# A change to a kernel

A Trainium2 kernel in raw Bass. Each change is traced through the code before it is run; then its result is given, and at the end why.

## The inputs

From the reference program:

~~~python
kernel_name = 'mk_early_fusion_d1_tok_img1024_r4_a0cbe5'
~~~

The reference program's inputs, by name, type and shape:

~~~text
x: float32 [4, 512, 256, 4]
txt: float32 [4, 32, 256]
L0_tok_weight: float32 [256, 4]
L0_tok_weighted_sum: float32 [256, 256]
L0_attn_Wq: float32 [256, 256]
L0_attn_Wk: float32 [256, 256]
L0_attn_Wv: float32 [256, 256]
L0_attn_Wg1: float32 [256, 16]
L0_attn_Wg2: float32 [16, 256]
L0_attn_bg2: float32 [256]
L0_attn_Wg: float32 [256, 256]
L0_attn_g_norm_w: float32 [16]
L0_attn_Wo: float32 [256, 256]
L0_ffn_Wr: float32 [256, 8]
L0_ffn_W1: float32 [8, 256, 1024]
L0_ffn_W3: float32 [8, 256, 1024]
L0_ffn_W2: float32 [8, 1024, 256]
~~~

## The kernel

This version passes the check below. Parts that the changes do not touch are left out, as marked.

~~~python
from contextlib import ExitStack
import numpy as np
import concourse.bass as bass
from concourse import mybir
F32 = mybir.dt.float32
F32R = mybir.dt.float32r
I32 = mybir.dt.int32
ALU = mybir.AluOpType
ACT = mybir.ActivationFunctionType
AX = mybir.AxisListType
P = 128
B, S, D, TX = 4, 512, 256, 32
DP = 4
L = S + TX
# ... lines 15 to 17 left out
DT = D // P
H, HD = 16, 16
CH = [P] * (S // P) + [TX]
NC = len(CH)
ST = [P * c for c in range(NC)]
LP = P * NC
NW = L // 2
EPS = 1e-5
GLN = 16.0
QSCALE = HD ** -0.5
E, FF, TOPK = 8, 1024, 2
CAP = -(-T * TOPK * 5 // (4 * E))
# ... lines 30 to 44 left out
BODY = [
    ("hold_residual",), ("load_x", 0), ("load_x", 1), ("load_txt",),
    ("decay_proj", 0, 0), ("decay_proj", 0, 1), ("decay_proj", 1, 0), ("decay_proj", 1, 1),
# ... lines 48 to 58 stand in the diff
    ("x_turn", 3, 1), ("ln1_apply", 1), ("ln1_stats", 2), ("ln1_rsqrt", 2), ("attn_out", 0), ("ln2_stats", 0),
    ("scores", 3), ("state", 2), ("head_norm", 1), ("mix", 2), ("k_turn", 3), ("ln2_rsqrt", 0), ("embed", 3),
    ("ln1_apply", 2), ("ln1_stats", 3), ("ln1_rsqrt", 3), ("attn_out", 1), ("ln2_stats", 1), ("ln2_apply", 0),
# ... lines 62 to 70 left out
FOR_NEXT = {"load_x", "load_txt", "x_turn", "embed", "ln1_stats", "ln1_rsqrt", "ln1_apply", "xn_turn"}
LAST = [s for s in BODY if s[0] not in FOR_NEXT]
CW = CAP // 2
TILES = [(h * CW + r, min(P, CW - r)) for h in range(2) for r in range(0, CW, P)]
NT = len(TILES)
HALF = FT // 2
# ... lines 77 to 95 left out
EXPERT_AHEAD = [("load_w13", 0)] + [("w13_split", f) for f in range(HALF)] + [("load_w13", 1)] + \
# ... lines 97 to 102 left out
LAST = LAST[:_at] + [EXPERT_AHEAD[0]] + LAST[_at:]
# ... lines 104 to 108 left out
BANK = {}
for _s in BODY:
    if _s[0] in PROJ:
        BANK[_s] = _n % 4
        _n += 1
for _c in range(NC):
# ... lines 115 to 120 left out
    BANK["router", _c] = 7
    BANK["embed", _c] = (7, 5)[_c % 2]
    BANK["xn_turn", _c] = (5, 7)[_c % 2]
# ... lines 124 to 129 stand in the diff
READER = {
# ... lines 131 to 137 stand in the diff
    "x_turn": {"pe": 1, "act": 1, "dve": 1}, "embed": {"pe": 1, "act": 1},
    "ln1_stats": {"dve": 1}, "ln1_rsqrt": {"act": 1}, "ln1_apply": {"dve": 1},
    "xn_turn": {"pe": 1, "act": 1, "dve": 1},
# ... lines 141 to 147 stand in the diff
    "ln2_stats": {"dve": 1}, "ln2_rsqrt": {"act": 1}, "ln2_apply": {"dve": 1, "sp": 16},
    "xn2_turn": {"pe": 1, "act": 1}, "router": {"pe": 1, "dve": 1},
    "top2": {"dve": 1}, "gate_exp": {"act": 1}, "rank": {"pe": 1}, "slots": {"dve": 1},
# ... lines 151 to 160 left out
    return sum(s[0] == kind for s in steps)
class Walk:
    def __init__(self, steps, i, prologue, body):
# ... lines 164 to 170 stand in the diff
        return [BANK[step]] if step in BANK else []
    def times(self, step, back=0):
        of_kind = [s for s in (self.prologue if self.i is None else self.body) if s[0] == step[0]]
# ... lines 174 to 176 left out
        per, before = count_of(self.body, step[0]), count_of(self.prologue, step[0])
# ... lines 178 to 189 left out
def image(steps, b):
    return Walk(steps, b, PROLOGUE, BODY)
def expert(steps, e):
    return Walk(steps, e, EXPERT_PROLOGUE, EXPERT)
def fusion_kernel(nc, x, txt, tok_weight, tok_sum, wq, wk, wv, wg1, wg2, bg2, wg, g_norm, wo, wr, w1, w3, w2, out,
                  slot_table, xn_rows):
    ctx = ExitStack()
    with ctx:
        def sb(name, shape, dt=F32):
            return ctx.enter_context(nc.sbuf_tensor("sb_" + name, shape, dt))
        def sem(name):
            return ctx.enter_context(nc.semaphore(name))
# ... lines 202 to 205 left out
        at = [0]
# ... lines 207 to 216 left out
        w5 = rc(5, 2, DT, D)
        xn_hi, xn_lo = rc(DT, LP), rc(DT, LP)
        q_hi, q_lo = rc(DT, 2, LP), rc(DT, 2, LP)
        k_hi, k_lo = rc(DT, LP), rc(DT, LP)
        at[0] = 0
        w13 = rc(FT, 2, 2, DT, P)
        w2s = rc(FT, 2, D)
        at[0] = 2 * 2 * KT * P + 2 * KT * D + 5 * 2 * DT * D
# ... lines 225 to 230 left out
        zq = sb("zq", [P, DT, L])
        gk = sb("gk", [P, DT, L])
        dec = sb("dec", [P, DT, L])
        gate = sb("gate", [P, DT, L])
        vp = sb("vp", [P, NC, 8, 3, HD])
# ... lines 236 to 241 stand in the diff
        og = sb("og", [P, 2, DT, P])
        xn2 = sb("xn2", [P, NC, D])
        x2t = sb("x2t", [P, 2, DT, P])
        raw13 = sb("raw13", [P, 2048])
        raw2 = sb("raw2", [P, 1024])
        wo_sb = sb("wo", [P, DT, D])
        wr_sb = sb("wr", [P, DT, E])
        ident = sb("ident", [P, P])
        upper = sb("upper", [P, P])
        strict = sb("strict", [P, P])
        ones = sb("ones", [P, P])
        blocks = sb("blocks", [P, 8, HD])
        evenodd = sb("evenodd", [P, 2])
        tokw = sb("tokw", [P, DT, DP])
        bias = sb("bias", [P, DT])
# ... lines 257 to 279 left out
        att_flat = att[:, :, :, :, :].rearrange("p r j n t -> p (r j n t)")
        xe = att_flat[:, 0:NT * D].rearrange("p (n d) -> p n d", n=NT)
        ye = att_flat[:, NT * D:2 * NT * D].rearrange("p (n d) -> p n d", n=NT)
        gate_flat = gate[:, :, :].rearrange("p h t -> p (h t)")
        dec_flat = dec[:, :, :].rearrange("p h t -> p (h t)")
        g_index = sb("g_index", [P, NT, 2])
# ... lines 286 to 299 stand in the diff
            key = (who, step if step in moved and who in ("sp", "pool") else step[0])
            if img.waited.get(key, -2 * len(late)) >= mark:
                return
            img.waited[key] = mark
            if step in moved and who in ("sp", "pool"):
                unit = 16 * TRANSFERS.get(step[0], 1)
                if img.i is not None:
                    eng.wait_ge(moved[step], (img.i - back + 2) * unit)
                elif not back:
                    eng.wait_ge(moved[step], unit)
                return
            n = img.times(step, back)
            if n is not None:
                eng.wait_ge(done[who, step[0]], n * PARTS[step[0]][who])
        def finish(ins, who, step):
            if step in moved and who in ("sp", "pool"):
                ins.then_inc(moved[step], 16)
            else:
                ins.then_inc(done[who, step[0]], PARTS[step[0]][who])
        class Chain:
            def __init__(self, who, eng):
                self.who, self.eng, self.base, self.n = who, eng, 0, 0
            def __call__(self, ins):
                self.n += 1
                ins.then_inc(chain[self.who], 1)
                self.eng.wait_ge(chain[self.who], self.base + self.n)
            def start(self, base):
                self.base, self.n = base, 0
        def settle(eng):
            eng.sem_inc(ready["settled"], 1)
        def first_wait_credit(eng, who):
            if who == "sp":
                for step, s in moved.items():
                    if step not in PROLOGUE + EXPERT_PROLOGUE:
                        eng.sem_inc(s, 16 * TRANSFERS.get(step[0], 1))
            for (e, k), s in done.items():
                if e == who and not count_of(PROLOGUE + EXPERT_PROLOGUE, k):
                    eng.sem_inc(s, count_of(BODY + EXPERT, k))
        def images(eng, walk, chained=None, per=0):
            walk(image(PROLOGUE, None))
            start = chained.base + chained.n if chained else 0
            with eng.Fori(0, B - 1) as b:
                if chained:
                    chained.start(b * per + start)
# ... lines 344 to 349 left out
        def bank_free(pe, img, step):
            for bank in img.banks(step):
                other, back = img.before_in_bank(step, bank)
                if other == ("rank",):
                    wait(pe, "dve", img, ("slots",), back)
                elif other is not None:
                    wait(pe, READER[other[0]], img, other, back)
        def experts(eng, walk):
            walk(expert(EXPERT_FIRST, None))
            with eng.Fori(0, E - 1) as e:
                walk(expert(EXPERT, e))
            walk(expert(LAST_EXPERT, E - 1))
        def attention_over(eng):
# ... lines 363 to 368 stand in the diff
        CHN = S // P
        @block.sync
        def _(sp):
# ... lines 372 to 374 left out
            def load(dst, src, scattered=False):
                nonlocal loads
                sp.dma_start(dst, src, allow_slow_non_contiguous=scattered).then_inc(w_in, 16)
# ... lines 378 to 382 left out
            def expert_step(ex, s):
                kind, a = s[0], s[1:]
                this = 0 if ex.i is None else ex.i
                nxt = 0 if ex.i is None else ex.i + 1
                if kind == "load_w13":
# ... lines 388 to 393 stand in the diff
                        sp.dma_start(raw[:, w, :, :], w13_in[w][nxt, :, :, cols]).then_inc(moved[s], 16)
                elif kind == "load_w2":
                    prev = ("w2_split", FT - 1 if a[0] == 0 else HALF - 1)
# ... lines 397 to 400 left out
                elif kind in ("load_gather_index", "load_scatter_index"):
# ... lines 402 to 405 left out
                    else:
                        wait(sp, "pool", ex, ("scattered",), 1)
                        wait(sp, "dve", ex, ("down", NT - 1), 1)
                    dst = g_index if gathers else s_index
                    for h in range(2):
                        base = (nxt if gathers else this) * CAP + h * CW
# ... lines 412 to 415 left out
                        if CW % P:
                            sp.dma_start(dst[0:CW % P, h * NT // 2 + n, :],
                                         table[bass.ds(base + n * P, CW % P), :]).then_inc(moved[s], 16)
# ... lines 419 to 433 left out
                        finish(sp.dma_start(x_in[:, c % 2, :], x_tiles[nxt * CHN + c, :, :]), "sp", s)
# ... lines 435 to 477 left out
        def _(pool):
# ... lines 479 to 493 left out
            pool.affine_select(out=blocks[:, :, :], in_=blocks[:, :, :], compare_op=ALU.is_ge, fill=0.0,
                               base=HD - 1, pattern=[[HD, P // HD], [0, HD]], channel_multiplier=-1).then_inc(made, 1)
# ... lines 496 to 510 left out
            pool.affine_select(out=valid[:, :], in_=valid[:, :], compare_op=ALU.is_gt, fill=0.0,
                               base=TX + (NC - 1) * P, pattern=[[-P, NC]], channel_multiplier=-1).then_inc(made, 1)
# ... lines 513 to 518 left out
            def expert_step(ex, s):
                kind, a = s[0], s[1:]
                if kind == "w13_split":
# ... lines 522 to 524 left out
                    cols = slice(f % HALF * P, (f % HALF + 1) * P)
# ... lines 526 to 534 left out
                elif kind == "gather":
                    n = a[0]
                    wait(pool, "sp", ex, ("load_gather_index",))
                    wait(pool, "pe", ex, ("xe_turn", n), 1)
# ... lines 539 to 543 left out
                elif kind == "scatter":
                    n = a[0]
                    wait(pool, "dve", ex, ("down", n))
                    r = TILES[n][1]
                    settle(pool)
                    pool.indirect_dma_start(
                        out_rows, bass.IndirectOffsetOnAxis(ap=s_index[0:r, n, 0:1].bitcast(I32), axis=0),
                        ye[0:r, n, :], None, compute_op=ALU.add).then_inc(ready["rows_added"], 16)
                elif kind == "scattered":
                    pool.wait_ge(ready["rows_added"], (ex.i + 1) * (16 * NT))
                    pool.sem_inc(done["pool", "scattered"], 1)
# ... lines 555 to 558 left out
            def steps(img):
                for s in img.steps:
# ... lines 561 to 564 left out
                    if kind == "hold_residual":
                        wait(pool, "dve", img, ("ln1_apply", 4), 1)
                        wait(pool, "act", img, ("embed", 3), 1)
                        for c in range(NC):
# ... lines 569 to 575 stand in the diff
                        wait(pool, "act", img, s)
                        wait(pool, "dve", img, ("k_proj", hf, 1))
                        wait(pool, "pe", img, ("scores", 4), 1)
                        finish(pool.tensor_tensor(k_lo[:, hf, 0:L], gk[:, hf, :],
                                                  k_hi[:, hf, 0:L].bitcast(F32), ALU.subtract), "pool", s)
                    elif kind == "table_scatter":
                        wait(pool, "dve", img, ("slots",))
                        settle(pool)
                        for c in range(NC):
                            for k in range(2):
                                pool.indirect_dma_start(
                                    slot_table, bass.IndirectOffsetOnAxis(ap=slot_of[0:CH[c], k, c:c + 1], axis=0),
                                    rows[0:CH[c], k, c, :], None).then_inc(ready["table_rows_out"], 16)
                        pool.wait_ge(ready["table_rows_out"], (img.i + 1) * (16 * 2 * NC))
                        pool.sem_inc(done["pool", "table_scatter"], 1)
            pool.wait_ge(ready["table_out"], 17)
            images(pool, steps)
            attention_over(pool)
            for c in range(NC):
                wait(pool, "sp", image(LAST, B - 1), ("ln2_apply", c))
                wait(pool, "sp", image(LAST, B - 1), ("attn_out", c))
            pool.wait_ge(ready["zero_rows_out"], 32)
            experts(pool, expert_steps)
        @block.scalar
        def _(act):
# ... lines 601 to 622 left out
            def expert_step(ex, s):
                kind, a = s[0], s[1:]
                if kind == "w13_split":
# ... lines 626 to 632 left out
                    cols = slice(f % HALF * P, (f % HALF + 1) * P)
# ... lines 634 to 665 left out
            def steps(img):
                act.preload_act_table_set("natural_log_exp_and_others")
                for s in img.steps:
# ... lines 669 to 698 left out
                    elif kind == "decay_proj":
# ... lines 700 to 703 left out
                        wait(act, "act", img, ("qk_split", 1), 1)
                        finish(act.activation(zq[:, hf, n * NW:(n + 1) * NW], ps[BANK[s]][:, 0:NW], ACT.Identity,
                                              bias=bias[:, hf:hf + 1]), "act", s)
# ... lines 707 to 711 left out
                    elif kind == "decay_exp":
                        hf = a[0]
                        wait(act, "dve", img, ("decay_sum", hf))
                        wait(act, "dve", img, ("state", 3), 1)
                        act.activation(dec[:, hf, :], gk[:, hf, :], ACT.Exp, scale=1.0 / GLN)
                        finish(act.activation(gk[:, hf, :], gk[:, hf, :], ACT.Exp, scale=-1.0 / GLN), "act", s)
                    elif kind == "v_proj":
# ... lines 719 to 721 left out
                        wait(act, "pe", img, ("mix", c), 1)
# ... lines 723 to 725 left out
                    elif kind == "gate_proj":
                        hf, n = a
                        wait(act, "pe", img, s)
                        wait(act, "dve", img, ("mix", 4), 1)
# ... lines 730 to 732 left out
                    elif kind == "qk_split":
                        hf = a[0]
                        wait(act, "dve", img, ("q_proj", hf, 1))
                        wait(act, "dve", img, ("k_proj", hf, 1))
                        wait(act, "pe", img, ("scores", 4), 1)
# ... lines 738 to 743 stand in the diff
                        prev = ("state", c - 2) if c >= 2 else ("state", c + 2)
                        wait(act, "pe", img, prev, 0 if c >= 2 else 1)
                        finish(act.activation(kt[:, c % 2, :], ps[BANK[s]][:, 0:D], ACT.Copy), "act", s)
# ... lines 747 to 759 left out
                    elif kind == "xn2_turn":
# ... lines 761 to 763 left out
                        wait(act, "pe", img, ("router", c - 2) if c >= 2 else ("router", 4), 0 if c >= 2 else 1)
# ... lines 765 to 772 left out
            attention_over(act)
            experts(act, expert_steps)
        @block.vector
# ... lines 776 to 781 stand in the diff
            dve.tensor_reduce(evenodd[:, 1:2], blocks[:, 1:8:2, 0:1], AX.XY, ALU.add).then_inc(ready["product_made"], 1)
            for hf in range(DT):
                dve.tensor_tensor(
                    prod[:, hf, :].rearrange("p (i d) -> p i d", d=DP),
                    xn[:, hf, :].rearrange("p (i a) -> p i a", a=1).to_broadcast([P, D, DP]),
                    tokw[:, hf:hf + 1, :].to_broadcast([P, D, DP]), ALU.mult).then_inc(ready["product_made"], 1)
# ... lines 788 to 790 left out
            dve.tensor_copy(tinit[:, :, 0].bitcast(I32), tinit[:, :, 0]).then_inc(ready["table_out"], 1)
            for n in range(4):
                dve.wait_ge(ready["split_hi_made"], n + 1)
                dve.tensor_tensor(w5[:, n + 1, 1, :, :], raw13[:, n * 512:(n + 1) * 512].rearrange("p (h o) -> p h o", h=DT),
                                  w5[:, n + 1, 0, :, :].bitcast(F32), ALU.subtract).then_inc(ready["split_lo_made"], 1)
            for n in range(4):
                dve.wait_ge(ready["we_hi_made"], n + 1)
                dve.tensor_tensor(we_lo[:, 2 * n:2 * n + 2, :], ps[n][:, :].rearrange("p (k o) -> p k o", k=2),
                                  we_hi[:, 2 * n:2 * n + 2, :].bitcast(F32), ALU.subtract).then_inc(ready["we_lo_made"], 1)
            dve.wait_ge(ready["split_hi_made"], 5)
            dve.tensor_tensor(w5[:, 0, 1, :, :], ps[5][:, :].rearrange("p (h o) -> p h o", h=DT),
                              w5[:, 0, 0, :, :].bitcast(F32), ALU.subtract).then_inc(ready["split_lo_made"], 1)
# ... lines 803 to 817 left out
            def expert_step(ex, s):
# ... lines 819 to 826 left out
                elif kind == "up":
# ... lines 828 to 830 left out
                    cols = slice(h * CW, (h + 1) * CW)
                    finish(dve.tensor_tensor(dec_flat[:, cols], ps[2 * h + 1][:, 0:CW], gate_flat[:, cols], ALU.mult),
                           "dve", s)
                elif kind == "h_split":
                    f, h = a
                    wait(dve, "act", ex, s)
                    cols = slice(h * CW, (h + 1) * CW)
# ... lines 838 to 851 left out
            def steps(img):
                for s in img.steps:
# ... lines 854 to 878 left out
                    elif kind == "ln2_apply":
                        c = a[0]
                        wait(dve, "act", img, ("ln2_rsqrt", c))
                        wait(dve, "pe", img, ("xn2_turn", c), 1)
# ... lines 883 to 891 left out
                    elif kind == "decay_abs":
# ... lines 893 to 895 left out
                        wait(dve, "act", img, ("qk_split", 1), 1)
                        wait(dve, "pool", img, ("qk_split", 1), 1)
                        finish(dve.scalar_tensor_tensor(gk[:, hf, :], zq[:, hf, :], -1.0, zq[:, hf, :],
                                                        ALU.mult, ALU.min), "dve", s)
                    elif kind == "decay_sum":
                        hf = a[0]
                        wait(dve, "act", img, ("decay_log", hf))
                        link(dve.scalar_tensor_tensor(zq[:, hf, :], zq[:, hf, :], 0.0, gk[:, hf, :],
# ... lines 904 to 912 stand in the diff
                        wait(dve, "pe", img, s)
                        wait(dve, "act", img, ("decay_exp", hf))
                        finish(dve.scalar_tensor_tensor(zq[:, hf, w], ps[BANK[s]][:, 0:NW], QSCALE, dec[:, hf, w],
                                                        ALU.mult, ALU.mult), "dve", s)
                    elif kind == "k_proj":
# ... lines 918 to 920 left out
                        wait(dve, "act", img, ("decay_exp", hf))
# ... lines 922 to 930 left out
                    elif kind == "scores":
# ... lines 932 to 934 left out
                        wait(dve, "pe", img, ("mix", c - 2) if c >= 2 else ("mix", 4), 0 if c >= 2 else 1)
# ... lines 936 to 941 left out
                    elif kind == "state":
                        c = a[0]
                        wait(dve, "pe", img, s)
                        if c >= 1:
# ... lines 946 to 963 stand in the diff
                        r = CH[c]
                        wait(dve, "act", img, s)
# ... lines 966 to 971 left out
                    elif kind == "head_norm":
# ... lines 973 to 975 left out
                        wait(dve, "dve", img, ("mix", c))
                        finish(dve.tensor_tensor(og[:, c % 2, :, 0:r], og[:, c % 2, :, 0:r],
                                                 rs[:, 0:DT * r].rearrange("p (h t) -> p h t", h=DT), ALU.mult), "dve", s)
                    elif kind == "attn_out":
# ... lines 980 to 982 left out
                        wait(dve, "pool", img, ("hold_residual",))
# ... lines 984 to 991 left out
                    elif kind == "top2":
                        wait(dve, "dve", img, ("router", 4))
                        wait(dve, "dve", img, ("slots",), 1)
                        wait(dve, "pe", img, ("rank",), 1)
# ... lines 996 to 1020 left out
                    elif kind == "slots":
# ... lines 1022 to 1030 left out
                        rank = ps[BANK["rank",]][:, 0:NC * E].rearrange("p (c e) -> p c e", c=NC)
# ... lines 1032 to 1052 left out
        def _(pe):
# ... lines 1054 to 1074 left out
            def three(out_ap, pairs):
                n = 3 * len(pairs)
                i = 0
                for (a_hi, a_lo), (b_hi, b_lo) in pairs:
                    for lhs, rhs in ((a_hi, b_hi), (a_hi, b_lo), (a_lo, b_hi)):
                        ins = pe.matmul(out_ap, lhs, rhs, start=(i == 0), stop=(i == n - 1))
                        i += 1
                return ins
            ahead = expert(EXPERT_AHEAD, None)
            def expert_step(ex, s):
# ... lines 1085 to 1094 left out
                elif kind == "up":
                    f, h = a
                    wait(pe, "pool", ex, ("w13_split", f), 1)
                    wait(pe, "dve", ex, ("xe_turn", (h + 1) * NT // 2 - 1), 1)
                    cols = slice(h * CW, (h + 1) * CW)
# ... lines 1100 to 1121 left out
            def steps(img):
                for s in img.steps:
                    kind, a = s[0], s[1:]
# ... lines 1125 to 1131 stand in the diff
                        c, q = a
                        wait(pe, "sp", img, ("load_x", c))
                        for j in range(4):
# ... lines 1135 to 1137 left out
                    elif kind == "embed":
                        c = a[0]
                        wait(pe, "dve", img, ("x_turn", c, 1))
# ... lines 1141 to 1152 left out
                    elif kind in ("decay_proj", "q_proj", "k_proj", "gate_proj"):
# ... lines 1154 to 1158 left out
                        finish(three(bank[:, 0:NW], [((w5[:, w, 0, k, o], w5[:, w, 1, k, o]),
                                                      (xn_hi[:, k, t], xn_lo[:, k, t])) for k in range(DT)]), "pe", s)
                    elif kind == "v_proj":
                        c = a[0]
# ... lines 1163 to 1172 stand in the diff
                            for n, (kk, qq) in enumerate(((k_hi, q_hi), (k_hi, q_lo), (k_lo, q_hi))):
                                for j in range(4):
                                    rows_j = slice(32 * j, 32 * j + 32)
# ... lines 1176 to 1193 left out
                    elif kind == "mix":
                        c = a[0]
                        r = CH[c]
                        wait(pe, "dve", img, ("scores", c))
                        if c:
# ... lines 1199 to 1213 stand in the diff
                        w = DT * CH[c]
                        wait(pe, "act", img, ("mix", c))
                        finish(pe.matmul(bank[:, 0:w], blocks[:, :, :].rearrange("p n v -> p (n v)"), sq[:, c % 2, 0:w],
# ... lines 1217 to 1225 left out
                    elif kind == "xn2_turn":
                        c = a[0]
                        r = CH[c]
                        wait(pe, "dve", img, ("ln2_apply", c))
# ... lines 1230 to 1234 left out
                    elif kind == "router":
                        c = a[0]
                        r = CH[c]
                        wait(pe, "act", img, ("xn2_turn", c))
# ... lines 1239 to 1242 left out
                    elif kind == "rank":
                        wait(pe, "dve", img, ("top2",))
                        for c in range(NC):
# ... lines 1246 to 1248 left out
                            ins = pe.matmul(bank[0:r, c * E:(c + 1) * E], ones[:, 0:r], cum[:, c, :],
                                            start=False, stop=True)
                        finish(ins, "pe", s)
# ... lines 1252 to 1261 stand in the diff
def build(nc, args, out):
    slot_table = nc.dram_tensor("slot_table", (TABLE, 2), F32).ap()
    xn_rows = nc.dram_tensor("xn_rows", (T + SPARE, D), F32).ap()
# ... lines 1265 to 1278 left out
~~~

## The check

Each version is built for the chip and then run in the instruction-level simulator with its race detector on. The run must end, and the outputs must be finite and agree with the reference within bounds. A version can fail by a data race, a semaphore race, a deadlock, NaN or inf, wrong values, a read of memory that it has not written, or a refusal by the build. The simulator fills memory that was never written with NaN and refuses most reads of bytes that still belong to an earlier tile.

## Change 1, to the kernel above

~~~diff
--- before.py
+++ after.py
@@ -48,11 +48,11 @@
     ("decay_abs", 0), ("v_proj", 0), ("v_proj", 1), ("decay_log", 0), ("decay_abs", 1), ("v_proj", 2),
     ("decay_log", 1), ("decay_sum", 0), ("v_proj", 3), ("v_proj", 4), ("decay_exp", 0),
     ("x_turn", 0, 0), ("x_turn", 0, 1), ("load_x", 2), ("decay_sum", 1), ("decay_exp", 1),
-    ("x_turn", 1, 0), ("x_turn", 1, 1), ("load_x", 3), ("embed", 0),
+    ("x_turn", 1, 0), ("x_turn", 1, 1), ("load_x", 3), ("range",), ("embed", 0), ("range_sum",),
     ("q_proj", 0, 0), ("q_proj", 0, 1), ("k_proj", 0, 0), ("k_proj", 0, 1), ("qk_split", 0),
     ("q_proj", 1, 0), ("q_proj", 1, 1), ("k_proj", 1, 0), ("k_proj", 1, 1), ("qk_split", 1),
     ("gate_proj", 0, 0), ("gate_proj", 0, 1), ("gate_proj", 1, 0), ("gate_proj", 1, 1),
-    ("embed", 1), ("ln1_stats", 0),
+    ("embed", 1), ("ln1_stats", 0), ("exact",),
     ("scores", 0), ("k_turn", 0), ("x_turn", 2, 0), ("x_turn", 2, 1), ("ln1_rsqrt", 0), ("ln1_stats", 1),
     ("scores", 1), ("state", 0), ("mix", 0), ("k_turn", 1), ("ln1_rsqrt", 1), ("ln1_apply", 0), ("embed", 2),
     ("scores", 2), ("state", 1), ("head_norm", 0), ("mix", 1), ("k_turn", 2), ("x_turn", 3, 0),
@@ -124,6 +124,7 @@
     for _q in range(2):
         BANK["x_turn", _c, _q] = 6
 BANK["rank",] = 5
+BANK["range_sum",] = 6
 for _t in range(NT):
     BANK["down", _t] = 4 + _t % 2
     BANK["xe_turn", _t] = 6 + _t % 2
@@ -131,7 +132,7 @@
     "x_turn": "dve", "embed": "act", "xn_turn": "dve", "decay_proj": "act", "v_proj": "act",
     "gate_proj": "act", "q_proj": "dve", "k_proj": "dve", "scores": "dve", "k_turn": "act",
     "state": "dve", "mix": "dve", "head_norm": "act", "attn_out": "dve", "xn2_turn": "act",
-    "router": "dve", "rank": "dve", "up": "dve", "down": "dve", "xe_turn": "dve",
+    "router": "dve", "rank": "dve", "range_sum": "dve", "exact": "dve", "up": "dve", "down": "dve", "xe_turn": "dve",
 }
 PARTS = {
     "load_x": {"sp": 16}, "load_txt": {"sp": 16}, "hold_residual": {"pool": 1},
@@ -141,7 +142,8 @@
     "decay_proj": {"pe": 1, "act": 1}, "decay_abs": {"dve": 1}, "decay_log": {"act": 1},
     "decay_sum": {"dve": 1}, "decay_exp": {"act": 1}, "v_proj": {"pe": 1, "act": 1},
     "gate_proj": {"pe": 1, "act": 1}, "q_proj": {"pe": 1, "dve": 1}, "k_proj": {"pe": 1, "dve": 1},
-    "qk_split": {"act": 1, "dve": 1, "pool": 1},
+    "qk_split": {"act": 1, "dve": 1, "pool": 1}, "range": {"dve": 1}, "range_sum": {"pe": 1, "dve": 1},
+    "exact": {"dve": 1},
     "scores": {"pe": 1, "dve": 1}, "k_turn": {"pe": 1, "act": 1}, "state": {"pe": 1, "dve": 1},
     "mix": {"pe": 1, "act": 1, "dve": 1}, "head_norm": {"pe": 1, "act": 1, "dve": 1},
     "attn_out": {"pe": 1, "dve": 1, "sp": 16},
@@ -164,7 +166,7 @@
         self.steps, self.i, self.prologue, self.body = steps, i, prologue, body
         self.waited = {}
     def banks(self, step):
-        if step[0] == "scores":
+        if step[0] in ("scores", "exact"):
             return range(4)
         if step[0] == "up":
             return [2 * step[2], 2 * step[2] + 1]
@@ -236,6 +238,11 @@
         att = sb("att", [P, 2, 4, 4, P])
         kt = sb("kt", [P, 2, D])
         state = sb("state", [P, 2, DT, P])
+        state0 = sb("state0", [P, DT, P])
+        lowest = sb("lowest", [P, 2])
+        floor = sb("floor", [P, 1])
+        exact_f = sb("exact_f", [1, 2])
+        exact_i = sb("exact_i", [1, 1], I32)
         stmp = sb("stmp", [P, DT, P])
         sq = sb("sq", [P, 2, DT * P])
         rs = sb("rs", [P, DT * P])
@@ -286,14 +293,24 @@
         s_index = sb("s_index", [P, NT, 2])
         prod = att[:, :, :, :, :].rearrange("p r j n t -> p (r j n t)")[:, 0:DT * KD].rearrange("p (h k) -> p h k", h=DT)
         ps = [psum(f"ps{i}") for i in range(8)]
+        ex_q, ex_a = att_flat[:, 0:2 * L], att_flat[:, 2 * L:4 * L]
+        ex_u, ex_s, ex_w = (att_flat[:, i * L:(i + 1) * L] for i in range(4, 7))
+        ex_k = raw13[:, 0:2 * L]
+        ex_v = xn2[:, :, :].rearrange("p c d -> p (c d)")[:, 0:2 * L]
+        ex_o = zq[:, :, :].rearrange("p h t -> p (h t)")
+        sel_in = raw2[:, 0:P].rearrange("p (n v) -> p n v", v=HD)
+        sel_out = raw2[:, P:2 * P].rearrange("p (n v) -> p n v", v=HD)
+        onehot = raw2[:, 2 * P:2 * P + HD]
+        hot = raw2[:, 2 * P + HD:2 * P + 3 * HD - 1]
         done = {(e, k): sem(f"{e}_{k}") for k, parts in PARTS.items() for e in parts
                 if e != "sp" and k != "gather"}
         moved = {s: sem("_".join(map(str, s))) for s in BODY + EXPERT if "sp" in PARTS[s[0]] or s[0] == "gather"}
         ready = {n: sem(n) for n in (
             "weights_in", "consts_made", "product_made", "we_turned", "we_hi_made", "we_lo_made",
             "split_hi_made", "split_lo_made", "g1_turned", "g1_copied", "decay_w_made",
-            "table_out", "table_rows_out", "rows_added", "zero_rows_out", "pads_zeroed", "settled")}
+            "table_out", "table_rows_out", "rows_added", "zero_rows_out", "pads_zeroed", "settled", "exact_none")}
         chain = {e: sem(f"{e}_chain") for e in ("act", "dve", "pool")}
+        exact = {e: sem(f"exact_{e}") for e in ("pe", "act", "dve")}
         def wait(eng, who, img, step, back=0):
             late = img.prologue if img.i is None else img.body
             mark = late.index(step) - back * len(late)
@@ -363,6 +380,11 @@
             last = image(LAST, B - 1)
             wait(eng, "pe", last, ("rank",))
             wait(eng, "dve", last, ("slots",))
+        def exact_path(eng, img, walk):
+            wait(eng, "dve", img, ("range_sum",))
+            place = eng.value_load(exact_i[0:1, 0:1], min_val=0, max_val=B)
+            with eng.If(place != 0):
+                walk(place - 1)
         block = ctx.enter_context(nc.Block())
         x_tiles = x.rearrange("b (c p) i d -> (b c) p (i d)", p=P)
         out_rows = out
@@ -388,6 +410,8 @@
                     prev = ("w13_split", FT - 1 if a[0] == 0 else HALF - 1)
                     wait(sp, "act", ex, prev, 1 - a[0])
                     wait(sp, "pool", ex, prev, 1 - a[0])
+                    if ex.i is None:
+                        wait(sp, "dve", image(LAST, B - 1), ("exact",))
                     raw = raw13[:, :].rearrange("p (w k f) -> p w k f", w=2, k=DT)
                     cols = slice(a[0] * HALF * P, (a[0] + 1) * HALF * P)
                     for w in range(2):
@@ -569,7 +593,10 @@
                             wait(pool, "sp", img, ("attn_out", c), 1)
                         wait(pool, "dve", img, ("attn_out", 4), 1)
                         wait(pool, "dve", img, ("ln2_apply", 4), 1)
+                        wait(pool, "dve", img, ("state", 0), 1)
+                        wait(pool, "pe", img, ("mix", 0), 1)
                         settle(pool)
+                        pool.memset(state0[:, :, :], 0.0)
                         finish(pool.tensor_copy(h_res[:, :, :], h_new[:, :, :]), "pool", s)
                     elif kind == "qk_split":
                         hf = a[0]
@@ -738,6 +765,16 @@
                         for e in range(2):
                             act.activation(q_hi[:, hf, e, 0:L], zq[:, hf, :], ACT.Copy, scale=evenodd[:, e:e + 1])
                         finish(act.activation(k_hi[:, hf, 0:L], gk[:, hf, :], ACT.Copy), "act", s)
+                    elif kind == "exact":
+                        def exact_act(before):
+                            base = before * EXACT_ACT
+                            act.wait_ge(exact["dve"], before * EXACT_DVE + 17)
+                            act.activation(ex_o, ex_o, ACT.Exp).then_inc(exact["act"], 1)
+                            act.wait_ge(exact["act"], base + 1)
+                            act.activation(ex_o, ex_o, ACT.Ln, bias=ones[:, 0:1]).then_inc(exact["act"], 1)
+                            act.wait_ge(exact["dve"], before * EXACT_DVE + 18)
+                            act.activation(ex_a, ex_a, ACT.Exp, scale=1.0 / GLN).then_inc(exact["act"], 1)
+                        exact_path(act, img, exact_act)
                     elif kind == "k_turn":
                         c = a[0]
                         wait(act, "pe", img, s)
@@ -776,6 +813,9 @@
         def _(dve):
             first_wait_credit(dve, "dve")
             link = Chain("dve", dve)
+            dve.memset(floor[:, :], FLOOR * GLN).then_inc(ready["exact_none"], 1)
+            dve.memset(exact_f[:, :], 0.0).then_inc(ready["exact_none"], 1)
+            dve.wait_ge(ready["exact_none"], 2)
             dve.wait_ge(ready["consts_made"], CONSTS)
             dve.wait_ge(ready["weights_in"], 16 * WEIGHT_LOADS)
             dve.tensor_reduce(evenodd[:, 0:1], blocks[:, 0:8:2, 0:1], AX.XY, ALU.add).then_inc(ready["product_made"], 1)
@@ -904,9 +944,89 @@
                                                       ALU.min, ALU.subtract))
                         for c in range(NC):
                             at_c = slice(ST[c], ST[c] + CH[c])
-                            ins = dve.tensor_tensor_scan(gk[:, hf, at_c], ones[:, 0:CH[c]], zq[:, hf, at_c], 0.0,
-                                                         ALU.mult, ALU.add)
+                            ins = dve.tensor_tensor_scan(gk[:, hf, at_c], zq[:, hf, at_c],
+                                                         floor[:, 0:1].to_broadcast([P, CH[c]]), 0.0, ALU.add, ALU.max)
                         finish(ins, "dve", s)
+                    elif kind == "range":
+                        wait(dve, "act", img, ("decay_exp", 1))
+                        dve.tensor_reduce(lowest[:, 0:1], dec[:, :, P - 1:S:P], AX.XY, ALU.min)
+                        link(dve.tensor_reduce(lowest[:, 1:2], dec[:, :, L - 1:L], AX.XY, ALU.min))
+                        finish(dve.tensor_scalar(lowest[:, :], lowest[:, :], LEAST, None, ALU.is_lt), "dve", s)
+                    elif kind == "range_sum":
+                        wait(dve, "pe", img, s)
+                        link(dve.tensor_reduce(exact_f[:, 0:1], ps[BANK[s]][0:1, 0:2], AX.X, ALU.add))
+                        link(dve.tensor_scalar(exact_f[:, 0:1], exact_f[:, 0:1], 0.0, None, ALU.is_gt))
+                        link(dve.tensor_tensor(exact_f[:, 1:2], exact_f[:, 1:2], exact_f[:, 0:1], ALU.add))
+                        finish(dve.tensor_tensor(exact_i[:, :], exact_f[:, 0:1], exact_f[:, 1:2], ALU.mult), "dve", s)
+                    elif kind == "exact":
+                        def exact_dve(before):
+                            base = before * EXACT_DVE
+                            pe_base = before * EXACT_PE
+                            n_done = [0]
+                            def linked(ins, at=None):
+                                if at is None:
+                                    n_done[0] += 1
+                                    at = base + n_done[0]
+                                ins.then_inc(exact["dve"], 1)
+                                dve.wait_ge(exact["dve"], at)
+                            wait(dve, "pe", img, ("mix", 4), 1)
+                            wait(dve, "dve", img, ("scores", 4), 1)
+                            wait(dve, "pe", img, ("xn2_turn", 4), 1)
+                            for c in range(NC):
+                                wait(dve, "sp", img, ("ln2_apply", c), 1)
+                            wait(dve, "act", img, ("qk_split", 1))
+                            wait(dve, "pool", img, ("qk_split", 1))
+                            wait(dve, "dve", img, ("qk_split", 1))
+                            wait(dve, "pool", img, ("hold_residual",))
+                            for i, (hf, n, w, dst) in enumerate(exact_products()):
+                                dve.wait_ge(exact["pe"], pe_base + i + 1)
+                                cols = slice(hf * L + n * NW, hf * L + (n + 1) * NW)
+                                dst = {"z": ex_a, "q": ex_q, "k": ex_k, "v": ex_v}[dst][:, cols]
+                                if w == 0:
+                                    linked(dve.tensor_scalar(dst, ps[i % 4][:, 0:NW], bias[:, hf:hf + 1], None, ALU.add))
+                                else:
+                                    linked(dve.tensor_scalar(dst, ps[i % 4][:, 0:NW], QSCALE if w == 1 else 1.0, None,
+                                                             ALU.mult))
+                            linked(dve.scalar_tensor_tensor(ex_o, ex_a, -1.0, ex_a, ALU.mult, ALU.min))
+                            dve.wait_ge(exact["act"], before * EXACT_ACT + 2)
+                            linked(dve.scalar_tensor_tensor(ex_a, ex_a, 0.0, ex_o, ALU.min, ALU.subtract))
+                            linked(dve.memset(ex_o, 0.0))
+                            linked(dve.memset(hot, 0.0))
+                            linked(dve.memset(hot[:, HD - 1:HD], 1.0))
+                            linked(dve.tensor_reduce(onehot, ident[:, :].rearrange("p (n v) -> p v n", v=HD), AX.X, ALU.add))
+                            dve.wait_ge(exact["act"], before * EXACT_ACT + 3)
+                            with dve.Fori(0, HD) as v:
+                                at_v, pe_v = base + n_done[0] + v * 14, pe_base + 16 + v * 4
+                                linked(dve.tensor_scalar(sel_in, blocks[:, :, :], onehot[:, bass.ds(v, 1)], None, ALU.mult),
+                                       at_v + 1)
+                                linked(dve.tensor_tensor(sel_out, blocks[:, :, :],
+                                                         hot[:, bass.ds(HD - 1 - v, HD)].rearrange("p (a v) -> p a v", a=1)
+                                                         .to_broadcast([P, P // HD, HD]), ALU.mult), at_v + 2)
+                                for hf in range(DT):
+                                    at = at_v + 2 + 6 * hf
+                                    dve.wait_ge(exact["pe"], pe_v + 2 * hf + 1)
+                                    for n in range(2):
+                                        cols = slice(n * NW, (n + 1) * NW)
+                                        linked(dve.tensor_tensor(ex_u[:, cols], ps[n][:, 0:NW],
+                                                                 ex_k[:, hf * L + n * NW:hf * L + (n + 1) * NW], ALU.mult),
+                                               at + n + 1)
+                                    linked(dve.tensor_tensor_scan(ex_s, ex_a[:, hf * L:(hf + 1) * L], ex_u, 0.0,
+                                                                  ALU.mult, ALU.add), at + 3)
+                                    linked(dve.tensor_tensor(ex_w, ex_s, ex_q[:, hf * L:(hf + 1) * L], ALU.mult), at + 4)
+                                    dve.wait_ge(exact["pe"], pe_v + 2 * hf + 2)
+                                    for n in range(2):
+                                        dst = ex_o[:, hf * L + n * NW:hf * L + (n + 1) * NW]
+                                        linked(dve.tensor_tensor(dst, dst, ps[2 + n][:, 0:NW], ALU.add), at + 5 + n)
+                            n_done[0] += HD * 14
+                            linked(dve.memset(k_hi[:, :, 0:L].bitcast(F32), 0.0))
+                            linked(dve.memset(k_lo[:, :, 0:L].bitcast(F32), 0.0))
+                            linked(dve.memset(gk[:, :, :], 0.0))
+                            linked(dve.memset(dec[:, :, :], 1.0))
+                            for hf in range(DT):
+                                linked(dve.tensor_copy(state0[:, hf, :], ident[:, :]))
+                            assert n_done[0] == EXACT_DVE, n_done[0]
+                        exact_path(dve, img, exact_dve)
+                        dve.sem_inc(done["dve", "exact"], 1)
                     elif kind == "q_proj":
                         hf, n = a
                         w = slice(n * NW, (n + 1) * NW)
@@ -946,18 +1066,16 @@
                             wait(dve, "pe", img, ("mix", c - 1))
                         else:
                             wait(dve, "pe", img, ("mix", 4), 1)
+                        wait(dve, "pool", img, ("hold_residual",))
                         end = ST[c] + P - 1
                         for hf in range(DT):
-                            dst = state[:, (c + 1) % 2, hf, :] if c == 0 else stmp[:, hf, :]
-                            ins = dve.scalar_tensor_tensor(dst, ps[BANK[s]][:, hf * P:(hf + 1) * P],
-                                                           dec[:, hf, end:end + 1],
-                                                           blocks[:, :, :].rearrange("p n v -> p (n v)"),
-                                                           ALU.mult, ALU.mult)
-                            if c:
-                                link(ins)
-                                ins = dve.scalar_tensor_tensor(state[:, (c + 1) % 2, hf, :], state[:, c % 2, hf, :],
-                                                               dec[:, hf, end:end + 1], stmp[:, hf, :],
-                                                               ALU.mult, ALU.add)
+                            old = state[:, c % 2, hf, :] if c else state0[:, hf, :]
+                            link(dve.scalar_tensor_tensor(stmp[:, hf, :], ps[BANK[s]][:, hf * P:(hf + 1) * P],
+                                                          dec[:, hf, end:end + 1],
+                                                          blocks[:, :, :].rearrange("p n v -> p (n v)"),
+                                                          ALU.mult, ALU.mult))
+                            ins = dve.scalar_tensor_tensor(state[:, (c + 1) % 2, hf, :], old, dec[:, hf, end:end + 1],
+                                                           stmp[:, hf, :], ALU.mult, ALU.add)
                         finish(ins, "dve", s)
                     elif kind == "mix":
                         c = a[0]
@@ -1125,7 +1243,7 @@
                     if kind in NEXT_EXPERT:
                         expert_step(ahead, s)
                         continue
-                    if "pe" in PARTS[kind] :
+                    if "pe" in PARTS[kind]:
                         bank_free(pe, img, s)
                     bank = ps[BANK[s]] if s in BANK else None
                     if kind == "x_turn":
@@ -1163,10 +1281,41 @@
                         t = slice(ST[c], ST[c] + P)
                         finish(three(bank[:, 0:D], [((xn_hi[:, k, t], xn_lo[:, k, t]),
                                                      (w5[:, 4, 0, k, :], w5[:, 4, 1, k, :])) for k in range(DT)]), "pe", s)
+                    elif kind == "range_sum":
+                        wait(pe, "dve", img, ("range",))
+                        finish(pe.matmul(bank[0:1, 0:2], ones[:, 0:1], lowest[:, :], start=True, stop=True), "pe", s)
+                    elif kind == "exact":
+                        bank_free(pe, img, s)
+                        def exact_pe(before):
+                            base, dve_base = before * EXACT_PE, before * EXACT_DVE
+                            for i, (hf, n, w, _) in enumerate(exact_products()):
+                                if i >= 4:
+                                    pe.wait_ge(exact["dve"], dve_base + i - 3)
+                                o, t = slice(hf * P, (hf + 1) * P), slice(n * NW, (n + 1) * NW)
+                                three(ps[i % 4][:, 0:NW], [((w5[:, w, 0, k, o], w5[:, w, 1, k, o]),
+                                                            (xn_hi[:, k, t], xn_lo[:, k, t])) for k in range(DT)]
+                                      ).then_inc(exact["pe"], 1)
+                            with pe.Fori(0, HD) as v:
+                                at_v = dve_base + 22 + v * 14
+                                for hf in range(DT):
+                                    at = at_v + 2 + 6 * hf
+                                    pe.wait_ge(exact["dve"], at)
+                                    for n in range(2):
+                                        ins = pe.matmul(ps[n][:, 0:NW], sel_in.rearrange("p n v -> p (n v)"),
+                                                        ex_v[:, hf * L + n * NW:hf * L + (n + 1) * NW],
+                                                        start=True, stop=True)
+                                    ins.then_inc(exact["pe"], 1)
+                                    pe.wait_ge(exact["dve"], at + 4)
+                                    for n in range(2):
+                                        ins = pe.matmul(ps[2 + n][:, 0:NW], sel_out.rearrange("p n v -> p (n v)"),
+                                                        ex_w[:, n * NW:(n + 1) * NW], start=True, stop=True)
+                                    ins.then_inc(exact["pe"], 1)
+                        exact_path(pe, img, exact_pe)
                     elif kind == "scores":
                         c = a[0]
                         r = CH[c]
                         if c == 0:
+                            wait(pe, "dve", img, ("exact",))
                             wait(pe, "dve", img, ("qk_split", 1))
                             wait(pe, "pool", img, ("qk_split", 1))
                         for hf in range(DT):
@@ -1199,15 +1348,14 @@
                             wait(pe, "dve", img, ("state", c - 1))
                         for hf in range(DT):
                             cols = slice(hf * r, (hf + 1) * r)
-                            if c:
-                                pe.matmul(bank[:, cols], state[:, c % 2, hf, :], zq[:, hf, ST[c]:ST[c] + r],
-                                          start=True, stop=False, skip_group_check=True)
+                            pe.matmul(bank[:, cols], state[:, c % 2, hf, :] if c else state0[:, hf, :],
+                                      zq[:, hf, ST[c]:ST[c] + r], start=True, stop=False, skip_group_check=True)
                             for e in range(2):
                                 for j in range(4):
                                     v48 = vp[0:r, c, 4 * hf + j, :, :].rearrange("p a v -> p (a v)")
                                     ins = pe.matmul(bank[32 * j:32 * j + 32, cols], v48[:, e * HD:e * HD + 2 * HD],
                                                     att[0:r, c % 2, j, 2 * hf + e, 0:r],
-                                                    start=(c == 0 and e == 0), stop=(e == 1), skip_group_check=True)
+                                                    start=False, stop=(e == 1), skip_group_check=True)
                         finish(ins, "pe", s)
                     elif kind == "head_norm":
                         c = a[0]
@@ -1252,10 +1400,17 @@
             images(pe, steps)
             attention_over(pe)
             experts(pe, expert_steps)
+LEAST, FLOOR = 1e-26, -70.0
+EXACT_PE = 16 + 4 * HD
+EXACT_ACT = 3
+EXACT_DVE = 22 + 14 * HD + 6
+def exact_products():
+    return [(hf, n, w, name) for hf in range(DT) for n in range(2)
+            for w, name in ((0, "z"), (1, "q"), (2, "k"), (4, "v"))]
 WEIGHT_LOADS = 19
 CONSTS = 20
 ACT_CHAIN = 17
-DVE_CHAIN = 100
+DVE_CHAIN = 106
 _INS = ["x", "txt", "L0_tok_weight", "L0_tok_weighted_sum", "L0_attn_Wq", "L0_attn_Wk", "L0_attn_Wv", "L0_attn_Wg1",
         "L0_attn_Wg2", "L0_attn_bg2", "L0_attn_Wg", "L0_attn_g_norm_w", "L0_attn_Wo", "L0_ffn_Wr", "L0_ffn_W1",
         "L0_ffn_W3", "L0_ffn_W2"]
~~~

### Trace

1. Hunks in order.
   - BODY gains `range`, `range_sum`, `exact`; `range_sum` takes bank 6, `exact` takes banks 0 to 3.
   - READER, PARTS and `banks` gain the entries.
   - New SBUF: `state0`, `lowest`, `floor`, `exact_f`, `exact_i`; views over `att`, `raw13`, `xn2`, `zq`, `raw2`.
   - New semaphores: `exact_none` and three `exact_*`, beside the PARTS ones.
   - `exact_path` adds a value load and an If.
   - SP's first `load_w13` waits for `exact`.
   - Pool zeroes `state0` in `hold_residual`.
   - ACT, DVE and PE gain exact bodies; the decay scan gains a floor.
   - `state` and `mix` use `state0` at chunk 0.
   - DVE_CHAIN goes from 100 to 106.

2. Chain count. `range` links once and `range_sum` three times. `state` formerly linked 0 at c=0 and 2 at each of c=1..3, so 6; now 2 at each of 4 chunks, so 8. The growth is 1 + 3 + 2 = 6, and 106 agrees. EXACT_DVE: 16 products, then `scalar_tensor_tensor` 17, the subtract 18, memsets and reduce 19 to 22, 14 × 16, then four memsets and two copies. That is 22 + 224 + 6, equal to the constant.

3. New small buffers. `floor` and `exact_f` are written by DVE, which then waits `exact_none` ≥ 2. `lowest[:, 0:1]` and `lowest[:, 1:2]` are both written before the linked `tensor_scalar`. PE reads `lowest` after `wait(pe, "dve", img, ("range",))`. `exact_i` is written before the `range_sum` finish, and each engine's value load follows `wait(eng, "dve", img, ("range_sum",))`. Can the next image overwrite it early? DVE `range` waits for ACT `decay_exp` 1 of that image, after ACT's load in ACT order; `range_sum` waits PE `range_sum`. Ordered.

4. Values with the branch not taken. The scan forms max(zq + previous, floor), the old running sum where the floor is inactive. Zero `state0` makes the new state product at c=0 equal the old one. In `mix`, the `state0` matmul with `start=True` covers all 128 partitions of its columns. By the Trainium skill's PSUM page this clears the bits of the bank's written quadrants and sets them for those columns. The attention matmuls with `start=False` then add onto zero. At hf=1 the start clears hf=0's bits, but hf=0's columns are finished by then and data is kept.

5. Legality. Pool's memset of `state0` is in SBUF. The `range_sum` matmul is fp32 into `ps[6][0:1, 0:2]`. DVE reads at most one PSUM input in each new operation. No new operand here is on a memory its engine cannot reach. Space grows by about 1 KiB for `state0` plus a few bytes.

6. `state0` ordering. Pool writes it after waiting for the previous `state` 0 on DVE and `mix` 0 on PE. The reader on DVE has `wait(dve, "pool", img, ("hold_residual",))`. Is that wait emitted? `wait` returns when `img.waited.get(key, ...) >= mark`, and the exact DVE body has already asked for the same step. That request lies inside `with eng.If(place != 0)`, so the later one emits nothing. The bookkeeping happens while the code is built, whichever way the branch goes. Another path exists: PE `scores` 0 waits Pool's `qk_split` 1, issued after `hold_residual` on Pool, and DVE `state` waits PE `state`. This one closes by that chain.

7. The same cache applies to every `wait` in `exact_dve`, since `exact_path` neither saves nor restores `img.waited`.
   - `("mix", 4)` back 1 from PE: DVE's previous `mix` 4 waited ACT's `mix`, itself behind PE's. Covered.
   - `("xn2_turn", 4)` back 1 from PE: this suppresses all five `("xn2_turn", c)` waits in `ln2_apply`. DVE's previous `router` 4 waited PE's router, which follows the turns. Covered.
   - `qk_split` from ACT and Pool: PE `scores` 0 waits Pool 1, and Pool's step waits ACT's. Covered for consumers through PE.

8. Another set is `for c in range(NC): wait(dve, "sp", img, ("ln2_apply", c), 1)`. The key is (sp, step) because the step is in `moved`, so five keys are marked. These waits concern SP's DMA that reads `xn2[:, c]` of the previous image and adds 16 to `moved[("ln2_apply", c)]`. `ln2_apply` on DVE overwrites the single-buffered `xn2` each image. Its wait for that DMA stands in left-out lines after the `xn2_turn` wait; if emitted through `wait` with the same step and back 1, it is now dropped.

9. Is that DMA ordered otherwise? Take b=1 with `place` 0. DVE skips the five waits in the If and, on the reading above, meets none in `ln2_apply`. Pool's `hold_residual` waits SP's `attn_out` DMAs and DVE's `ln2_apply`, not SP's `ln2_apply`. Pool's waits for SP's `ln2_apply` come only after all images. PE and ACT readers concern the turn, not the DMA. The Trainium skill's DMA page says the full semaphore increment is the ordering an author has, and that completion is not FIFO per issuing engine. So another DMA's completion is not counted on here. With the branch skipped, the DMA read of image 0 and DVE's write of image 1 to `xn2[:, 0]` have no direct wait between them in the printed lines.

10. The taken branch executes those waits, so it has no such gap. Whether the drawn inputs take it depends on `LEAST` = 1e-26 for exp of the chunk decay, an extreme that ordinary draws would not reach. With the branch skipped the numbers stay right, since a whole image usually separates the two accesses; the detector's view matters.

11. Other places. PE's `exact` calls `bank_free` outside the If, and ACT's exact body makes no cached wait. SP's added wait for `exact` concerns an early step of the last image, and DVE increments it on both branches, so no cycle appears.

12. Forecast. The strongest finding is the conditional wait that removes the unconditional wait between SP's store from `xn2` and DVE's next `ln2_apply`, present on every skipped image. If nothing else orders the two, it is a memory race rather than a value error. The doubt left is the unseen lines of `ln2_apply`.

Verdict before the run: it fails with a data race (chance of passing: 24 in 100).

### Result

The version was refused by the build.

~~~text
negative_wait: it waits on a semaphore against a negative constant, or a register that may be negative, for which a chip waits for ever: leave such a wait out: ['Activation_tmp_1103', 'Activation_tmp_1109', 'Activation_tmp_1113', 'Activation_tmp_1378', 'Activation_tmp_1384', 'Activation_tmp_1388', 'DVE_tmp_2112', 'DVE_tmp_2118', 'DVE_tmp_2121', 'DVE_tmp_2125
loaded_wait: it waits on a semaphore against a value that is loaded from memory and that nothing bounds; a chip waits for ever on a negative one: load it with value_load(min_val=, max_val=), which asserts them, or wait against max(value, 0): ['Activation_tmp_1103', 'Activation_tmp_1109', 'Activation_tmp_1113', 'Activation_tmp_1378', 'Activation_tmp_1384', 'Activation_tmp_1388', 'DVE_tmp_2112', 'DVE_tmp_2118', 'DVE_tmp_2121', 'DVE_tmp_2125
~~~

## Trying a fix

Both complaints name the same registers; the printed list is cut after DVE_tmp_2125. They are thresholds in ACT and DVE; PE likely stands in the cut part. `exact_path` loads `place` with bounds 0 and B, then passes `place - 1`, whose range starts at -1. `before * EXACT_DVE + 17` can thus reach 17 - 252 = -235 as far as bounds show. The test `place != 0` does not narrow them. The call `walk(place - 1)` set this off. The repair has to supply a nonnegative earlier count: subtract the flag from the running count on DVE, store it in a second cell, and load that cell inside the branch. Mending this source covers all three engines. Steps 6 to 8 also found waits cached inside the If; restoring `img.waited` afterwards in `exact_path` mends that slip for every engine.

~~~diff
--- before.py
+++ after.py
@@ -243,5 +243,5 @@
         floor = sb("floor", [P, 1])
         exact_f = sb("exact_f", [1, 2])
-        exact_i = sb("exact_i", [1, 1], I32)
+        exact_i = sb("exact_i", [1, 2], I32)
         stmp = sb("stmp", [P, DT, P])
         sq = sb("sq", [P, 2, DT * P])
@@ -384,6 +384,8 @@
             wait(eng, "dve", img, ("range_sum",))
             place = eng.value_load(exact_i[0:1, 0:1], min_val=0, max_val=B)
+            waited = dict(img.waited)
             with eng.If(place != 0):
-                walk(place - 1)
+                walk(eng.value_load(exact_i[0:1, 1:2], min_val=0, max_val=B - 1))
+            img.waited = waited
         block = ctx.enter_context(nc.Block())
         x_tiles = x.rearrange("b (c p) i d -> (b c) p (i d)", p=P)
@@ -958,5 +960,6 @@
                         link(dve.tensor_scalar(exact_f[:, 0:1], exact_f[:, 0:1], 0.0, None, ALU.is_gt))
                         link(dve.tensor_tensor(exact_f[:, 1:2], exact_f[:, 1:2], exact_f[:, 0:1], ALU.add))
-                        finish(dve.tensor_tensor(exact_i[:, :], exact_f[:, 0:1], exact_f[:, 1:2], ALU.mult), "dve", s)
+                        dve.tensor_tensor(exact_i[:, 1:2], exact_f[:, 1:2], exact_f[:, 0:1], ALU.subtract)
+                        finish(dve.tensor_tensor(exact_i[:, 0:1], exact_f[:, 0:1], exact_f[:, 1:2], ALU.mult), "dve", s)
                     elif kind == "exact":
                         def exact_dve(before):
~~~

Each threshold now starts from a loaded value in 0 to B - 1 and only multiplies and adds nonnegative terms, so no bound falls below zero. The new DVE write is unlinked and precedes the finishing one, so `DVE_CHAIN` stays 106. Restoring the cache brings back unconditional waits, all on events already needed. The remaining risk is the exact path's own hazards or a second refusal hidden so far, together with a checker that loses bounds through multiplication. Chance of passing: 66 in 100.

The patched version passed the check.

The pass confirms that loading the earlier count with bounds 0 and B - 1 satisfies the build; the patched version was not run on a chip. As to the refusal, the patch only quiets the check. Inside the branch the second cell holds the same number as `place - 1`, which the guard already keeps at zero or above, so the exact path's counts are as they were. Only the restored waits change the order of the program. Its price is one more DVE operation, a second load in the branch, and some repeated waits. Restoring `img.waited` was not tested alone, so its need is unproven; the naming of PE is a guess at the cut part. The result does not say whether the branch was taken.

## Why change 1 failed

The rule comes from the message: a wait target whose range may reach below zero is refused. That a bound declared at a load is carried through the expressions built from it is inferred: the targets from `place - 1` were refused, and the same expressions over a load with bounds 0 and B - 1 passed. Before the change, the printed wait targets came from constants and from loop indices such as `(img.i - back + 2) * unit`, with `back` at most 1, so none took a value loaded from memory.

The guard keeps the value -1 from being used at run time, but the refusal shows that the check did not take it into account. The build refused the version of change 1, so it was never run.

On a chip. The build refuses this version, so no program exists and nothing reaches a chip.

The trace in hindsight. No step looked at the range of `before`. Step 2 recounted `EXACT_DVE` as 252 and stopped, although ACT's wait targets use it. Step 11 passed over ACT's body with "makes no cached wait". No step carried `min_val=0` through `place - 1`.

Steps 8, 9 and 12 ranked an `xn2` race first. The refusal came before any run and does not bear that finding out. The patched version restores the cached waits as well, so its pass does not show whether they were needed; the rest of `ln2_apply` is not printed.

Step 3 is also loose: `link` is on the second `tensor_reduce` into `lowest`, while the `tensor_scalar` carries `finish`.

To carry over. When a change computes wait targets from a value loaded at run time, put the declared `min_val` through the whole expression, offsets included. Do not count on an enclosing If to narrow the range for the build's check.
